# A change to a kernel

A Trainium2 kernel in raw Bass. Each change is traced through the code before it is run; then its result is given, and at the end why.

## The inputs

From the reference program:

~~~python
kernel_name = 'mk_recurrent_d2_jaxref_r8_d492d1'
~~~

The reference program's inputs, by name, type and shape:

~~~text
L0_attn_x: float32 [16, 256, 128]
L0_attn_A: float32 [64, 64]
L0_attn_Bw: float32 [64, 128]
L0_attn_Bb: float32 [64]
L0_attn_Cw: float32 [128, 64]
L0_attn_Cb: float32 [128]
L0_attn_Dw: float32 [128, 128]
L0_attn_Db: float32 [128]
L0_attn_W_ih: float32 [384, 128]
L0_attn_b_ih: float32 [384]
L0_attn_W_hh: float32 [384, 128]
L0_attn_b_hh: float32 [384]
L0_attn_proj_w: float32 [128, 128]
L0_attn_proj_b: float32 [128]
L0_attn_gate_w: float32 [2, 128]
L0_attn_gate_b: float32 [2]
L0_ffn_Wr: float32 [128, 8]
L0_ffn_W1: float32 [8, 128, 512]
L0_ffn_b1: float32 [8, 512]
L0_ffn_W2: float32 [8, 512, 128]
L0_ffn_b2: float32 [8, 128]
L1_attn_wq: float32 [1024, 128]
L1_attn_bq: float32 [1024]
L1_attn_wk: float32 [1024, 128]
L1_attn_bk: float32 [1024]
L1_attn_wv: float32 [1024, 128]
L1_attn_bv: float32 [1024]
L1_attn_wo: float32 [128, 1024]
L1_attn_bo: float32 [128]
L1_ffn_router_w: float32 [160, 128]
L1_ffn_expert_bias: float32 [160]
L1_ffn_w_gate: float32 [160, 64, 128]
L1_ffn_w_down: float32 [160, 128, 64]
L1_ffn_w_gate_shared: float32 [64, 128]
L1_ffn_w_down_shared: float32 [128, 64]
~~~

## The kernel

This version passes the check below. Parts that the changes do not touch are left out, as marked.

~~~python
from contextlib import ExitStack
import numpy as np
import concourse.bass as bass
from concourse import mybir
ALU = mybir.AluOpType
ACT = mybir.ActivationFunctionType
F32 = mybir.dt.float32
BF16 = mybir.dt.bfloat16
I32 = mybir.dt.int32
F32R = mybir.dt.float32r
U8 = mybir.dt.uint8
AX_X = mybir.AxisListType.X
P = 128
B, T = 16, 256
NTOK = B * T
NT = NTOK // P
NG = NTOK // 512
E0, F0 = 8, 512
FC = F0 // P
CAP0 = int(NTOK * 1.25 / E0)
SLOTS0 = 2 * CAP0 * E0
UNITS0 = 2 * CAP0 // 256
STEPS_MOE = UNITS0 * E0 * 4
STEPS_BEFORE = 40
STEPS_RESIDENT = 0
EPS = 1e-5
HEADS, HD = 16, 64
PAIRS = HEADS // 2
E1, TOPK1, F1 = 160, 8, 64
SLOT_TILES = -(-(NTOK * TOPK1 // P + E1 // 2) // 8) * 8
SLOTS = SLOT_TILES * P
NBODY = SLOT_TILES // 8
HB = B // 2
class Count:
    def __init__(self, sem):
        self.sem, self.n = sem, 0
    def raised_by(self, ins):
        self.n += 1
        ins.then_inc(self.sem, 1)
        return self.n
def build(nc, x, gin_w, half_w, misc_w, cols, rows, b2, w1, b1, w2,
          attn_w, attn_cols, attn_rows, router, router_row, w_gate, w_down, shared_gate, shared_down,
          jcols, sel_w, iotas, out):
    with ExitStack() as ctx:
        def sb(name, shape, dt=F32):
            return ctx.enter_context(nc.sbuf_tensor(name, shape, dt))
        def bank(name):
            return ctx.enter_context(nc.psum_tensor(name, [P, 512], F32))
        def sem(name):
            return ctx.enter_context(nc.semaphore(name))
# ... lines 51 to 66 left out
        def sb(name, shape, dt=F32, stack=layer0):
            return stack.enter_context(nc.sbuf_tensor(name, shape, dt))
# ... lines 69 to 83 left out
        slots0_xT = sb("slots0_xT", [P, 256])
        slots0_y = sb("slots0_y", [P, 2, P])
        second = sb("second", [P, NT, P])
        slot_to = sb("slot_to", [P, NT, 2], I32)
# ... lines 88 to 96 left out
        zg = sb("zg", [P, 16])
        omz = sb("omz", [P, 16])
        newn = sb("newn", [P, 16])
        scr = hist_g[:, :, :].rearrange("p b t -> p (b t)")
        scr2 = hist_s[:, :, :].rearrange("p b t -> p (b t)")
        layer0.close()
        def sb(name, shape, dt=F32):
            return ctx.enter_context(nc.sbuf_tensor(name, shape, dt))
        def under(name, before, shape, dt):
            with ExitStack() as stack:
                if before:
                    stack.enter_context(nc.sbuf_tensor(name + "_before", [P, before], F32))
                return stack.enter_context(nc.sbuf_tensor(name, shape, dt))
        w_high1 = under("w_high1", NTOK, [P, 2 * HEADS * HD], F32R)
        gate1 = sb("gate1", [P, E1 * F1])
        down_stack = ExitStack()
        down1 = down_stack.enter_context(nc.sbuf_tensor("down1", [P, E1 // 2, P], F32))
        down_stack.close()
        comb = sb("comb", [P, NT, E1])
        place = sb("place", [P, NT, E1])
        w_high0 = under("w_high0", NTOK // 2, [P, 2 * HEADS * HD], F32R)
        att = sb("att", [P, NT, P])
        chosen = att[:, :, :].rearrange("p n d -> p (n d)")[:, 0:NT * E1 // 2].bitcast(BF16) \
            .rearrange("p (n e) -> p n e", e=E1)
        att_flat = att[:, :, :].rearrange("p n d -> p (n d)")
        w_qk_high = [w_high0[:, :], w_high1[:, :]]
        hsT = gate1[:, 0:NTOK]
        w_low = under("w_low", 0, [P, 2 * HEADS * HD], F32R)
        aw = sb("aw", [P, 4, HEADS * HD])
        acols = sb("acols", [P, 2, PAIRS])
        arows = sb("arows", [P, HEADS * HD + P])
        sg_w = sb("sg_w", [P, F1])
        sd_w = sb("sd_w", [F1, P])
        place8 = sb("place8", [P, NT, TOPK1])
        slot = sb("slot", [P, NT, TOPK1], I32)
        w8 = sb("w8", [P, NT, TOPK1])
        top8 = sb("top8", [P, NT, TOPK1])
        pair_row = sb("pair_row", [1, 4 * P], U8)
        edge = sb("edge", [P, SLOT_TILES])
        iota = sb("iota", [P, P + E1 // 2])
        slot_iota, pair_iota = iota[:, 0:P], iota[:, P:P + E1 // 2]
        jcol = sb("jcol", [P, 4])
        tile_e = sb("tile_e", [P, 4])
        tile_edge = sb("tile_edge", [P, 4])
        tile_u8 = sb("tile_u8", [P, 4], U8)
        rows_g = sb("rows_g", [P, 16, P])
        small = rows_g[:, :, :].rearrange("p n d -> p (n d)")
        rT = small[:, 0:E1]
        cnt_f, cnt_inc, cnt_even, first_odd = (small[:, E1 + E1 // 2 * k:E1 + E1 // 2 * (k + 1)] for k in range(4))
        sel_f = small[:, E1:E1 + 63]
        cnt_i = small[:, 3 * E1:3 * E1 + E1 // 2].bitcast(I32)
        rrow, offs = small[0:1, 4 * E1:5 * E1], small[:, 5 * E1:6 * E1]
        junk = small[:, 6 * E1:8 * E1].rearrange("p (k e) -> p k e", e=E1)
        par_row = small[:, 8 * E1:8 * E1 + 4 * P]
        bias_b = par_row[0:65, 0:E1 // 2].bitcast(BF16)
        bf = small[:, 8 * E1 + 4 * P:].bitcast(BF16)
        upper_b, ones_b, sel_b, tile_tot = bf[:, 0:P], bf[:, P:2 * P], bf[:, 2 * P:2 * P + 63], bf[0:NT, 320:320 + E1]
        attn_stack = ExitStack()
        def sb(name, shape, dt=F32, stack=attn_stack):
            return stack.enter_context(nc.sbuf_tensor(name, shape, dt))
        xb = sb("xb", [P, 2 * P])
        xr = sb("xr", [P, 2, T], F32R)
        qT = sb("qT", [P, 2, 2, T], F32R)
        kT = sb("kT", [P, 2, 2, T], F32R)
        v_sb = sb("v_sb", [P, 2, 2, P])
        probs = sb("probs", [P, 2, 2, T])
        probsT = sb("probsT", [P, 2, 2, T])
        negmax = sb("negmax", [P, 2, 2])
        sums = sb("sums", [P, 4, 2, 2])
        rsums = sb("rsums", [P, 2, 2])
        ctx_sb = sb("ctx_sb", [P, 2, P])
        ctxT = sb("ctxT", [P, 2 * P])
        attn_stack.close()
        def sb(name, shape, dt=F32):
            return ctx.enter_context(nc.sbuf_tensor(name, shape, dt))
        slots_x = sb("slots_x", [P, 2, 512])
        slots_xT = sb("slots_xT", [P, 2, 512])
        hid = sb("hid", [P, 2, 512])
        hidT = sb("hidT", [P, 2, 512])
        own = rows_g[:, 8:16, :].rearrange("p (h s) d -> p h (s d)", h=2)
        slots_y = sb("slots_y", [P, 2, 512])
        ps_rec = [bank("ps_rec0"), bank("ps_rec1")]
        ps_up = [bank("ps_up0"), bank("ps_up1")]
        ps_y = ctx.enter_context(nc.psum_tensor("ps_y", [P, 2, 512], F32))
        ps_t = [bank("ps_t0"), bank("ps_t1")]
        ps_r, ps_n, ps_zv, ps_rows = ps_rec[0], ps_rec[1], ps_t[0], ps_t[1]
        ps_qk, ps_v, ps_s, ps_ctx, ps_o = ps_rec[0], ps_rec[1], ps_up, ps_t[0], ps_t[1]
        x_loaded = [sem(f"x_loaded{c}") for c in range(4)]
        consts_loaded = sem("consts_loaded")
        w1_loaded = [sem("w1_loaded0"), sem("w1_loaded1")]
        w2_loaded = [sem("w2_loaded0"), sem("w2_loaded1")]
        dve_done = sem("dve_done")
        centred = sem("centred")
        squared = sem("squared")
        var_ready = sem("var_ready")
        std_ready = sem("std_ready")
        xn_ready = sem("xn_ready")
        turned = sem("turned")
        xnT_ready = sem("xnT_ready")
        gin_mm = sem("gin_mm")
        gin_act = sem("gin_act")
        gin_dve = sem("gin_dve")
        biases_ready = sem("biases_ready")
        bias_rows = sem("bias_rows")
        zeros_ready = sem("zeros_ready")
        logits_ready = sem("logits_ready")
        shifted = sem("shifted")
        exps_ready = sem("exps_ready")
        onehot_ready = sem("onehot_ready")
        ranks_ready = sem("ranks_ready")
        slots0_ready = sem("slots0_ready")
        zeroed0 = sem("zeroed0")
        first_scaled = sem("first_scaled")
        scattered0 = [sem("scattered0_even"), sem("scattered0_odd")]
        gathered0 = [sem("rows0_gathered_even"), sem("rows0_gathered_odd")]
        rnn_ready = sem("rnn_ready")
        ssm_ready = sem("ssm_ready")
        r_done = sem("r_done")
        n_done = sem("n_done")
        zv_done = sem("zv_done")
        thr_ready = sem("thr_ready")
        thzv_ready = sem("thzv_ready")
        sumn_ready = sem("sumn_ready")
        cand_ready = sem("cand_ready")
        x0_in = sem("x0_in")
        x0_turned = sem("x0_turned")
        x0T_ready = sem("x0T_ready")
        y0_out = sem("y0_out")
        y0_stored = sem("y0_stored")
        up_ready = sem("up_ready")
        gelu_ready = sem("gelu_ready")
        down_done = sem("down_done")
        dve_step = sem("dve_step")
        silu_th = sem("silu_th")
        acc_final = sem("acc_final")
        y_ready = sem("y_ready")
        y_scaled = sem("y_scaled")
        y_used = sem("y_used")
        x1_ready = sem("x1_ready")
        stored = sem("stored")
        table_ready = sem("table_ready")
        attn_loaded = sem("attn_loaded")
        experts_loaded = sem("experts_loaded")
        probs1_mm = sem("probs1_mm")
        probs1_ready = sem("probs1_ready")
        chosen_ready = sem("chosen_ready")
        counts_mm = sem("counts_mm")
        tot_ready = sem("tot_ready")
        place_mm = sem("place_mm")
        place_ready = sem("place_ready")
        slots_ready = sem("slots_ready")
        scattered = [sem("scattered_even"), sem("scattered_odd")]
        zeroed = sem("zeroed")
        table_stored = sem("table_stored")
        table_loaded = sem("table_loaded")
        bias_split = sem("bias_split")
        top_found = sem("top_found")
        marked = sem("marked")
        place_read = sem("place_read")
        xb_ready = sem("xb_ready")
        wq_scaled = sem("wq_scaled")
        w_split = sem("w_split")
        xr_high = sem("xr_high")
        xr_ready = sem("xr_ready")
        qk_high = sem("qk_high")
        q_mm = sem("q_mm")
        qk_ready = sem("qk_ready")
        v_mm = sem("v_mm")
        v_ready = sem("v_ready")
        scores_done = sem("scores_done")
        max_ready = sem("max_ready")
        exp_done = sem("exp_done")
        tr_done = sem("tr_done")
        pt_copied = [sem("pt_copied0"), sem("pt_copied1")]
        pv_done = sem("pv_done")
        normed = sem("normed")
        ctxt_done = sem("ctxt_done")
        ctxT_ready = sem("ctxT_ready")
        out_done = sem("out_done")
        o_evicted = sem("o_evicted")
        weights_done = sem("weights_done")
        acc1_used = sem("acc1_used")
        own_ready = sem("own_ready")
        shared_mm = sem("shared_mm")
        shared_ready = sem("shared_ready")
        shared_y = sem("shared_y")
        y1_ready = sem("y1_ready")
        y1_silu = sem("y1_silu")
        y1_done = sem("y1_done")
        gathered = [sem(f"gathered{i}") for i in range(16)]
        x_in, x_turned, xT_ready, up1_done, silu1_done, h_turned, hT_ready, down1_done, y_out, y_stored = (
            [sem(f"{name}{h}") for h in range(2)] for name in
            ("x_in", "x_turned", "xT_ready", "up1_done", "silu1_done", "h_turned", "hT_ready",
             "down1_done", "y_out", "y_stored"))
        recip_done = sem("recip_done")
        xs_dram = nc.dram_tensor("xs_dram", (SLOTS, P), F32, kind="Internal").ap()
        ys_dram = nc.dram_tensor("ys_dram", (SLOTS, P), F32, kind="Internal").ap()
        xs0_dram = nc.dram_tensor("xs0_dram", (SLOTS0 + 2 * NTOK, P), F32, kind="Internal").ap()
        ys0_dram = nc.dram_tensor("ys0_dram", (SLOTS0 + P, P), F32, kind="Internal").ap()
        pair_dram = nc.dram_tensor("pair_dram", (4 * P,), U8, kind="Internal").ap()
        par_dram = nc.dram_tensor("par_dram", (4 * P,), F32, kind="Internal").ap()
        block = ctx.enter_context(nc.Block())
        @block.sync
        def _(sp):
            xd = x.rearrange("(n p) d -> p n d", p=P)
            for c in range(4):
                sp.dma_start(x_tok[:, 8 * c:8 * c + 8, :], xd[:, 8 * c:8 * c + 8, :]).then_inc(x_loaded[c], 16)
            sp.wait_ge(zeros_ready, 1)
            with sp.Fori(0, SLOTS0 // 1024) as i:
                sp.dma_start(xs0_dram[bass.ds(i * 1024, 1024), :].rearrange("(p r) d -> p (r d)", p=P), zeros[:, :]) \
                    .then_inc(zeroed0, 16)
            sp.dma_start(ys0_dram[SLOTS0:, :], zeros[:, 0:P]).then_inc(zeroed0, 16)
            with sp.Fori(0, SLOTS // 1024) as i:
                sp.dma_start(xs_dram[bass.ds(i * 1024, 1024), :].rearrange("(p r) d -> p (r d)", p=P), zeros[:, :]) \
                    .then_inc(zeroed, 16)
            def load_unit(g):
                sp.dma_start(slots0_x[:, :, :], xs0_dram[bass.ds(g * 256, 256), :].rearrange("(s p) d -> p s d", p=P)) \
                    .then_inc(x0_in, 16)
            for k in range(2):
                sp.wait_ge(scattered0[k], 16 * NT)
            load_unit(0)
            sp.sem_inc(y0_stored, 16)
            with sp.Fori(0, UNITS0 * E0) as g:
                sp.wait_ge(x0_turned, g + 1)
                load_unit((g + 1) % (UNITS0 * E0))
                sp.wait_ge(y0_out, g + 2)
                sp.dma_start(ys0_dram[bass.ds(g * 256, 256), :].rearrange("(s p) d -> p s d", p=P),
                             slots0_y[:, :, :]).then_inc(y0_stored, 16)
            sp.wait_ge(x1_ready, NG)
            sp.wait_ge(x0_in, 16 * (UNITS0 * E0 + 1))
            for dst, src in ((rT, router), (rrow, router_row), (sg_w[:, :], shared_gate),
                             (sd_w[:, :], shared_down), (aw[:, :, :], attn_w.rearrange("p (k n) -> p k n", k=4)),
                             (acols[:, :, :], attn_cols.rearrange("p (k n) -> p k n", k=2)),
                             (arows[:, :], attn_rows.partition_broadcast(P)), (jcol[:, :], jcols),
                             (sel_f, sel_w), (iota[:, :], iotas)):
                sp.dma_start(dst, src).then_inc(attn_loaded, 16)
            sp.dma_start(gate1[:, :], w_gate).then_inc(experts_loaded, 16)
            sp.wait_ge(table_ready, 2)
            sp.dma_start(pair_dram.rearrange("(p c) -> p c", p=P), tile_u8[:, :]).then_inc(table_stored, 16)
            sp.dma_start(par_dram.rearrange("(p c) -> p c", p=P), tile_edge[:, :]).then_inc(table_stored, 16)
            sp.wait_ge(table_stored, 32)
            sp.dma_start(pair_row[:, :], pair_dram.rearrange("(a n) -> a n", a=1)).then_inc(table_loaded, 16)
            sp.dma_start(par_row, par_dram.partition_broadcast(P)).then_inc(table_loaded, 16)
            sp.wait_ge(weights_done, 2 * 128)
            sp.dma_start(down1[:, :, :], w_down.rearrange("p (k n) -> p k n", n=P)).then_inc(experts_loaded, 16)
            def load_slots(it, h):
                sp.dma_start(slots_x[:, h, :].rearrange("p (s d) -> p s d", d=P),
                             xs_dram[bass.ds(it * 1024 + h * 512, 512), :].rearrange("(s p) d -> p s d", p=P)) \
                    .then_inc(x_in[h], 16)
            for k in range(2):
                sp.wait_ge(scattered[k], 16 * NT * TOPK1 // 2)
            sp.wait_ge(o_evicted, HB)
            for h in range(2):
                load_slots(0, h)
                sp.wait_ge(x_turned[h], 1)
                load_slots(1, h)
                sp.sem_inc(y_stored[h], 16)
            with sp.Fori(0, NBODY) as it:
                for h in range(2):
                    sp.wait_ge(x_turned[h], it + 2)
                    load_slots((it + 2) % NBODY, h)
                for h in range(2):
                    sp.wait_ge(y_out[h], it + 2)
                    sp.dma_start(ys_dram[bass.ds(it * 1024 + h * 512, 512), :].rearrange("(s p) d -> p s d", p=P),
                                 slots_y[:, h, :].rearrange("p (s d) -> p s d", d=P)).then_inc(y_stored[h], 16)
            outd = out.rearrange("(n p) d -> p n d", p=P)
            for g in range(NG):
                sp.wait_ge(y1_done, g + 1)
                sp.dma_start(outd[:, 4 * g:4 * g + 4, :], x_tok[:, 4 * g:4 * g + 4, :]).then_inc(stored, 16)
            sp.wait_ge(stored, 16 * NG)
            sp.wait_ge(zeroed, 16 * (SLOTS // 1024))
            for h in range(2):
                sp.wait_ge(x_in[h], 16 * (NBODY + 2))
                sp.wait_ge(y_stored[h], 16 * (NBODY + 1))
        @block.gpsimd
        def _(pool):
            nc.gpsimd.memset(zeros[:, :], 0.0).then_inc(zeros_ready, 1)
            def load_expert(e):
                pool.dma_start(w1_sb[:, e % 2, :], w1[e]).then_inc(w1_loaded[e % 2], 16)
                pool.dma_start(w2_sb[:, e % 2, :, :], w2[e].rearrange("(c p) d -> p c d", p=P)) \
                    .then_inc(w2_loaded[e % 2], 16)
            load_expert(0)
            load_expert(1)
            pool.wait_ge(slots0_ready, 1)
            pool.wait_ge(zeroed0, 16 * (SLOTS0 // 1024 + 1))
            pool.wait_ge(rnn_ready, STEPS_RESIDENT + 1)
            for n in range(NT):
                for k in range(2):
                    if n:
                        pool.wait_ge(scattered0[k], 16 * n)
                    nc.gpsimd.indirect_dma_start(xs0_dram, bass.IndirectOffsetOnAxis(ap=slot_to[:, n, k:k + 1], axis=0),
                                                 xn_tok[:, n, :], None).then_inc(scattered0[k], 16)
            for e in range(2, E0):
                pool.wait_ge(down_done, 4 * UNITS0 * (e - 1))
                load_expert(e)
            for k in range(2):
                pool.wait_ge(scattered0[k], 16 * NT)
            pool.wait_ge(y0_stored, 16 * (UNITS0 * E0 + 1))
            pool.wait_ge(rnn_ready, STEPS_BEFORE + STEPS_MOE + STEPS_RESIDENT + 1)
            for n in range(NT):
                for k, dst in enumerate((xn_tok, second)):
                    if n:
                        pool.wait_ge(gathered0[k], 16 * n)
                    nc.gpsimd.indirect_dma_start(dst[:, n, :], None, ys0_dram,
                                                 bass.IndirectOffsetOnAxis(ap=slot_from[:, n, k:k + 1], axis=0)) \
                        .then_inc(gathered0[k], 16)
            pool.wait_ge(slots_ready, 1)
            pool.wait_ge(zeroed, 16 * (SLOTS // 1024))
            for n in range(NT):
                for k in range(TOPK1):
                    if n or k >= 2:
                        pool.wait_ge(scattered[k % 2], 16 * (n * (TOPK1 // 2) + k // 2))
                    nc.gpsimd.indirect_dma_start(xs_dram, bass.IndirectOffsetOnAxis(ap=slot[:, n, k:k + 1], axis=0),
                                                 xn_tok[:, n, :], None).then_inc(scattered[k % 2], 16)
            for h in range(2):
                pool.wait_ge(y_stored[h], 16 * (NBODY + 1))
            for i in range(NT * TOPK1):
                if i >= 16:
                    pool.wait_ge(acc1_used, i - 15)
                if i >= 2:
                    pool.wait_ge(gathered[(i - 2) % 16], 16 * ((i - 2) // 16 + 1))
                nc.gpsimd.indirect_dma_start(rows_g[:, i % 16, :], None, ys_dram,
                                             bass.IndirectOffsetOnAxis(
                                                 ap=slot[:, i // TOPK1, i % TOPK1:i % TOPK1 + 1], axis=0)) \
                    .then_inc(gathered[i % 16], 16)
        @block.scalar
        def _(act):
            act.dma_start(misc[:, :], misc_w).then_inc(consts_loaded, 16)
            act.dma_start(ginw[:, :], gin_w).then_inc(consts_loaded, 16)
            act.dma_start(halfw[:, :], half_w).then_inc(consts_loaded, 16)
            act.dma_start(cols_sb[:, :], cols).then_inc(consts_loaded, 16)
            act.dma_start(rows_sb[:, :], rows).then_inc(consts_loaded, 16)
            act.dma_start(b2_sb[:, :], b2.partition_broadcast(P)).then_inc(consts_loaded, 16)
            act.dma_start(b1_sb[:, :], b1).then_inc(consts_loaded, 16)
            def layer_norm(layer, scratch):
                for c in range(4):
                    act.wait_ge(centred, 4 * layer + c + 1)
                    nc.scalar.activation(scratch[:, 1024 * c:1024 * c + 1024],
                                         xn_tok[:, 8 * c:8 * c + 8, :].rearrange("p n d -> p (n d)"),
                                         ACT.Square).then_inc(squared, 1)
                act.wait_ge(var_ready, layer + 1)
                nc.scalar.activation(ln_std[:, :], ln_sq[:, :], ACT.Sqrt, bias=eps_col[:, :], scale=1.0 / P) \
                    .then_inc(std_ready, 1)
            layer_norm(0, scr2)
            for g in range(NG):
                act.wait_ge(turned, g + 1)
                nc.scalar.copy(xnT[:, 512 * g:512 * g + 512], ps_t[g % 2][:, :]).then_inc(xnT_ready, 1)
                if g == 0:
                    act.wait_ge(biases_ready, 1)
                for k in range(2):
                    act.wait_ge(gin_mm, 4 * g + k + 1)
                    nc.scalar.activation(gin[:, k, 2 * g:2 * g + 2, :],
                                         ps_up[k][:, :].rearrange("p (b t) -> p b t", b=2),
                                         ACT.Identity, bias=gin_bias[:, k:k + 1]).then_inc(gin_act, 1)
            act.wait_ge(shifted, 1)
            nc.scalar.activation(scr[:, 0:256], scr[:, 0:256], ACT.Exp).then_inc(exps_ready, 1)
            nc.scalar.activation(gate[:, :, :], gate[:, :, :], ACT.Tanh, scale=0.5).then_inc(exps_ready, 1)
            def step(t):
                act.wait_ge(r_done, t + 1)
                nc.scalar.activation(th_r[:, :], ps_r[:, 0:16], ACT.Tanh, scale=0.5).then_inc(thr_ready, 1)
                act.wait_ge(zv_done, t + 1)
                nc.scalar.activation(th_zv[:, :, :].rearrange("p k b -> p (k b)"), ps_zv[:, 0:32], ACT.Tanh,
                                     scale=0.5).then_inc(thzv_ready, 1)
                act.wait_ge(sumn_ready, t + 1)
                nc.scalar.activation(cand[:, :], sumn[:, :], ACT.Tanh, scale=0.5).then_inc(cand_ready, 1)
            def rows_out(g):
                act.wait_ge(x0_turned, g + 1)
                nc.scalar.copy(slots0_xT[:, :], ps_rows[:, 0:256]).then_inc(x0T_ready, 1)
            def unit(e, g):
                for j, chunks in enumerate(((0,), (1, 2), (3,), ())):
                    step(STEPS_BEFORE + g * 4 + j)
                    for c in chunks:
                        act.wait_ge(up_ready, g * 4 + c + 1)
                        if c >= 2:
                            act.wait_ge(down_done, g * 4 + c - 1)
                        nc.scalar.activation(h_sb[:, c % 2, :], ps_up[c % 2][:, 0:256], ACT.Gelu,
                                             bias=b1_sb[:, bass.ds(e * 4 + c, 1)]).then_inc(gelu_ready, 1)
                rows_out(g + 1)
            act.wait_ge(consts_loaded, 16 * 7)
            nc.scalar.activation(h_sb[:, 0, 0:16], ident[:, 0:16], ACT.Gelu)
            with act.Fori(0, STEPS_BEFORE // 4) as u:
                for j in range(4):
                    step(u * 4 + j)
            rows_out(0)
            with act.Fori(0, E0) as e:
                with act.Fori(0, UNITS0) as i:
                    unit(e, e * UNITS0 + i)
            with act.Fori((STEPS_BEFORE + STEPS_MOE) // 4, T // 4) as u:
                for j in range(4):
                    step(u * 4 + j)
            for n in range(NT):
                act.wait_ge(y_ready, n + 1)
                nc.scalar.mul(gin[:, 1, n // 2, 128 * (n % 2):128 * (n % 2) + 128], ps_up[n % 2][:, 0:128],
                              gate[:, n, 0:1]).then_inc(y_scaled, 1)
            for c in range(4):
                act.wait_ge(acc_final, c + 1)
                nc.scalar.activation(gin[:, 0, :, :].rearrange("p b t -> p (b t)")[:, 1024 * c:1024 * c + 1024],
                                     xn_tok[:, 8 * c:8 * c + 8, :].rearrange("p n d -> p (n d)"), ACT.Tanh, scale=0.5) \
                    .then_inc(silu_th, 1)
            layer_norm(1, att_flat)
            for g in range(NG):
                act.wait_ge(turned, NG + g + 1)
                nc.scalar.copy(xnT[:, 512 * g:512 * g + 512], ps_t[g % 2][:, :]).then_inc(xnT_ready, 1)
            act.wait_ge(attn_loaded, 16 * 10)
            nc.scalar.mul(acols[:, 0, :], acols[:, 0, :], HD ** -0.5).then_inc(wq_scaled, 1)
            nc.scalar.mul(aw[:, 0, :], aw[:, 0, :], HD ** -0.5).then_inc(wq_scaled, 1)
            for n in range(NT):
                act.wait_ge(probs1_mm, n + 1)
                nc.scalar.activation(comb[:, n, :], ps_rec[n % 2][:, 0:E1], ACT.Sigmoid).then_inc(probs1_ready, 1)
            def copy_inputs(b, x):
                nc.scalar.activation(xb[:, :], xnT[:, bass.ds((b % B) * T, T)], ACT.Identity).then_inc(xb_ready, 1)
            def inputs_high(b, x):
                nc.scalar.activation(xr[:, 0, :], xnT[:, bass.ds((b % B) * T, T)], ACT.Identity).then_inc(xr_high, 1)
            def qk_out(p, j, x, waits):
                act.wait_ge(q_mm, p + 1 + x)
                if waits:
                    act.wait_ge(scores_done, p * 2 - 2)
                nc.scalar.activation(qT[:, j % 2, 0, :], ps_qk[:, 0:T], ACT.Identity, bias=acols[:, 0, j:j + 1])
                nc.scalar.activation(kT[:, j % 2, 0, :], ps_qk[:, T:2 * T], ACT.Identity, bias=acols[:, 1, j:j + 1]) \
                    .then_inc(qk_high, 1)
            def probs_out(h, waits):
                act.wait_ge(tr_done, h + 1)
                if waits:
                    act.wait_ge(pv_done, h - 1)
                nc.scalar.copy(probsT[:, 1, :, :].rearrange("p c t -> p (c t)"), ps_y[:, 1, :]) \
                    .then_inc(pt_copied[1], 1)
            def ctx_out(p, waits):
                act.wait_ge(ctxt_done, p + 1)
                if waits:
                    act.wait_ge(out_done, p)
                nc.scalar.copy(ctxT[:, :], ps_v[:, T:2 * T]).then_inc(ctxT_ready, 1)
# ... lines 528 to 571 left out
            def xT_out(it, h):
                act.wait_ge(x_turned[h], it + 1)
                nc.scalar.copy(slots_xT[:, h, :], ps_rec[h][:, :]).then_inc(xT_ready[h], 1)
            def silu(it, h):
                act.wait_ge(up1_done[h], it + 1)
                act.wait_ge(h_turned[h], it + 1)
                nc.scalar.activation(hid[:, h, :], ps_up[h][:, :], ACT.Silu).then_inc(silu1_done[h], 1)
# ... lines 579 to 601 left out
            def turn(g, layer=0):
                pe.wait_ge(xn_ready, 4 * layer + g // 2 + 1)
                if g >= 2:
                    pe.wait_ge(xnT_ready, NG * layer + g - 1)
                for s in range(4):
                    last = nc.tensor.transpose(ps_t[g % 2][:, 128 * s:128 * s + 128], xn_tok[:, 4 * g + s, :], ident)
                last.then_inc(turned, 1)
# ... lines 609 to 629 left out
            def keep_warm(n):
                for _ in range(n):
                    nc.tensor.matmul(ps_y[:, 1, :], warm_b[:, 0:P], warm_b[:, 0:512], start=True, stop=True)
            def input_r(t):
                nc.tensor.matmul(ps_r[:, 0:16], ident, gin[:, 0, :, t], start=True, stop=False, skip_group_check=True)
            def input_zv(t):
                nc.tensor.matmul(ps_zv[:, 0:32], ident, gin[:, 1:3, :, t], start=True, stop=False,
                                 skip_group_check=True)
# ... lines 638 to 658 left out
            def turn_rows(g):
                pe.wait_ge(x0_in, 16 * (g + 1))
                if not isinstance(g, int):
                    pe.wait_ge(x0T_ready, g)
                for s in range(2):
                    last = nc.tensor.transpose(ps_rows[:, P * s:P * s + P], slots0_x[:, s, :], ident)
                last.then_inc(x0_turned, 1)
            def up(g, ep, wbuf, j):
                if j == 0:
                    pe.wait_ge(x0T_ready, g + 1)
                    pe.wait_ge(w1_loaded[wbuf], 16 * (ep + 1))
                if j >= 2:
                    pe.wait_ge(gelu_ready, g * 4 + j - 1)
                nc.tensor.matmul(ps_up[j % 2][:, 0:256], w1_sb[:, wbuf, P * j:P * j + P], slots0_xT[:, :],
                                 start=True, stop=True).then_inc(up_ready, 1)
            def down(g, ep, wbuf, j):
                pe.wait_ge(gelu_ready, g * 4 + j + 1)
                if j == 0:
                    pe.wait_ge(w2_loaded[wbuf], 16 * (ep + 1))
                    pe.wait_ge(y0_out, g + 1)
                for s in range(2):
                    last = nc.tensor.matmul(ps_y[:, 0, P * s:P * s + P], h_sb[:, j % 2, P * s:P * s + P],
                                            w2_sb[:, wbuf, j, :], start=(j == 0 and s == 0), stop=(j == 3),
                                            skip_group_check=True)
                last.then_inc(down_done, 1)
            def unit(g, ep, wbuf):
                def last_early():
                    down(g, ep, wbuf, 2)
                    turn_rows(g + 1)
                t = STEPS_BEFORE + g * 4
                step(t, lambda: up(g, ep, wbuf, 0), lambda: up(g, ep, wbuf, 1))
                step(t + 1, lambda: up(g, ep, wbuf, 2), lambda: down(g, ep, wbuf, 0))
                step(t + 2, lambda: up(g, ep, wbuf, 3), lambda: down(g, ep, wbuf, 1))
                step(t + 3, last_early, lambda: down(g, ep, wbuf, 3))
# ... lines 693 to 757 left out
            def three_passes(dst, left, right):
                for k, (a_, b_) in enumerate(((0, 0), (0, 1), (1, 0))):
                    last = nc.tensor.matmul(dst, left[a_], right[b_], start=(k == 0), stop=(k == 2))
                return last
            def qk_mm(b, j, p, x):
                if not (isinstance(p, int) and p == 0):
                    pe.wait_ge(qk_ready, p + x)
                if j == 0:
                    pe.wait_ge(xr_ready, b + 1 + x)
                for k in range(2):
                    cols_k = slice(HEADS * HD * k + P * j, HEADS * HD * k + P * j + P)
                    last = three_passes(ps_qk[:, T * k:T * k + T],
                                        (w_qk_high[x][:, cols_k],
                                         w_low[:, cols_k]),
                                        (xr[:, 0, :], xr[:, 1, :]))
                last.then_inc(q_mm, 1)
            def v_mm_(b, j, p, x, ctx_before):
                pe.wait_ge(xb_ready, b + 1 + x)
                if not (isinstance(p, int) and p == 0):
                    pe.wait_ge(v_ready, p + x)
                if ctx_before:
                    pe.wait_ge(ctxT_ready, p - 2)
                for i in range(2):
                    last = nc.tensor.matmul(ps_v[:, P * i:P * i + P], xb[:, P * i:P * i + P],
                                            aw[:, 2, P * j:P * j + P], start=True, stop=True)
                last.then_inc(v_mm, 1)
            def both_scores(j):
                for i in range(2):
                    for k, (a_, b_) in enumerate(((0, 0), (0, 1), (1, 0))):
                        for a in range(2):
                            rows_a = slice(HD * a, HD * a + HD)
                            last = nc.tensor.matmul(ps_s[a][:, T * i:T * i + T],
                                                    qT[rows_a, j % 2, a_, P * i:P * i + P], kT[rows_a, j % 2, b_, :],
                                                    start=(k == 0), stop=(k == 2))
                            if i == 1 and k == 2:
                                last.then_inc(scores_done, 1)
            def turn_probs(h, p, a, waits):
                pe.wait_ge(exp_done, h * 2 + 2)
                if waits:
                    pe.wait_ge(pt_copied[a], p)
                for kc in range(2):
                    for i in range(2):
                        last = nc.tensor.transpose(ps_y[:, a, T * kc + P * i:T * kc + P * i + P],
                                                   probs[:, a, i, P * kc:P * kc + P], ident)
                last.then_inc(tr_done, 1)
            def values(h, p, j, a, x, waits):
                pe.wait_ge(pt_copied[a], p + 1)
                pe.wait_ge(v_ready, p + 1 + x)
                if a == 0 and waits:
                    pe.wait_ge(normed, p)
                for i in range(2):
                    for kc in range(2):
                        last = nc.tensor.matmul(ps_ctx[:, P * i + HD * a:P * i + HD * a + HD],
                                                probsT[:, a, kc, P * i:P * i + P],
                                                v_sb[:, j % 2, kc, HD * a:HD * a + HD],
                                                start=(kc == 0), stop=(kc == 1))
                last.then_inc(pv_done, 1)
            def turn_ctx(p, last_v):
                pe.wait_ge(normed, p + 1)
                pe.wait_ge(v_ready, last_v)
                for i in range(2):
                    last = nc.tensor.transpose(ps_v[:, T + P * i:T + P * i + P], ctx_sb[:, i, :], ident)
                last.then_inc(ctxt_done, 1)
            def project(p, j, b_out):
                pe.wait_ge(ctxT_ready, p + 1)
                if j == 0 and b_out is not None:
                    pe.wait_ge(o_evicted, b_out)
                for i in range(2):
                    last = nc.tensor.matmul(ps_o[:, P * i:P * i + P], ctxT[:, P * i:P * i + P],
                                            aw[:, 3, P * j:P * j + P], start=(j == 0 and i == 0), stop=(j == PAIRS - 1),
                                            skip_group_check=True)
                last.then_inc(out_done, 1)
# ... lines 830 to 875 left out
            def turn_slots(it, h):
                pe.wait_ge(x_in[h], 16 * (it + 1))
                if not isinstance(it, int):
                    pe.wait_ge(xT_ready[h], it)
                for s in range(4):
                    last = nc.tensor.transpose(ps_rec[h][:, P * s:P * s + P], slots_x[:, h, P * s:P * s + P], ident)
                last.then_inc(x_turned[h], 1)
            def turn_hidden(it, h):
                pe.wait_ge(silu1_done[h], it + 2)
                for s in range(4):
                    last = nc.tensor.transpose(ps_y[:, h, P * s:P * s + P], hid[:, h, P * s:P * s + P], ident)
                last.then_inc(h_turned[h], 1)
# ... lines 888 to 936 left out
        def _(dve):
            steps = Count(dve_done)
            def chain(ins):
                dve.wait_ge(dve_done, steps.raised_by(ins))
            def across(col, shape):
                return col.unsqueeze(len(shape) - 1).to_broadcast(shape)
            V = nc.vector
# ... lines 944 to 981 left out
            def s3(a, k):
                return scr[:, a:a + NT * k].rearrange("p (n e) -> p n e", e=k)
# ... lines 984 to 1062 left out
            def unit(e, g):
                for j in range(4):
                    step(STEPS_BEFORE + g * 4 + j)
                dve.wait_ge(down_done, g * 4 + 4)
                dve.wait_ge(y0_stored, 16 * (g + 1))
                V.tensor_tensor(slots0_y[:, :, :], ps_y[:, 0, 0:256].rearrange("p (s d) -> p s d", d=P),
                                b2_sb[:, bass.ds(e * P, P)].unsqueeze(1).to_broadcast([P, 2, P]), ALU.add) \
                    .then_inc(y0_out, 1)
# ... lines 1071 to 1125 left out
            def mark(n):
                dve.wait_ge(top_found, n + 1)
                V.match_replace(out=place[:, n, :], in_to_replace=top8[:, n, :], in_values=comb[:, n, :],
                                imm_value=-1.0).then_inc(marked, 1)
# ... lines 1130 to 1155 left out
            def placed(n):
                dve.wait_ge(place_read, n + 1)
                V.tensor_tensor(place[:, n, :], place[:, n, :], chosen[:, n, :], ALU.mult).then_inc(place_ready, 1)
            def places_of(n):
                dve.wait_ge(place_ready, n + 1)
                return V.max(place8[:, n, :], place[:, n, :])
# ... lines 1162 to 1180 left out
            chain(V.tensor_scalar(tile_e[:, :], tile_e[:, :], float(E1 // 2 - 1), None, ALU.min))
            V.tensor_copy(tile_u8[:, :], tile_e[:, :]).then_inc(table_ready, 1)
            for c in range(4):
                last = V.scalar_tensor_tensor(out=junk[:, c % 2, 0:E1 // 2], in0=pair_iota, scalar=tile_e[:, c:c + 1],
                                              in1=first_odd, op0=ALU.is_equal, op1=ALU.mult,
                                              accum_out=tile_edge[:, c:c + 1])
                chain(last)
            V.scalar_tensor_tensor(out=tile_edge[:, :], in0=jcol[:, :], scalar=-float(P), in1=tile_edge[:, :],
                                   op0=ALU.mult, op1=ALU.add).then_inc(table_ready, 1)
            chain(V.tensor_reduce(ln_sum[:, :], top8[:, :, :], AX_X, ALU.add))
            chain(V.tensor_scalar(ln_sum[:, :], ln_sum[:, :], 1e-9, None, ALU.add))
            chain(V.reciprocal(ln_mean[:, :], ln_sum[:, :]))
            def weights_of(n, k):
                if not (isinstance(n, int) and n == 0 and k < 2):
                    dve.wait_ge(weights_done, n * TOPK1 + k - 1)
                V.scalar_tensor_tensor(out=junk[:, k % 2, :], in0=place[:, n, :], scalar=place8[:, n, k:k + 1],
                                       in1=comb[:, n, :], op0=ALU.is_equal, op1=ALU.mult,
                                       accum_out=w8[:, n, k:k + 1]).then_inc(weights_done, 1)
            def add_row(m, t4, k):
                n = m * 4 + t4
                dve.wait_ge(gathered[(t4 % 2) * 8 + k], 16 * (m * 2 + t4 // 2 + 1))
                row = rows_g[:, (t4 % 2) * 8 + k, :]
                if k == 0:
                    V.tensor_scalar(xn_tok[:, n, :], row, w8[:, n, 0:1], None, ALU.mult).then_inc(acc1_used, 1)
                else:
                    dve.wait_ge(acc1_used, m * 32 + t4 * 8 + k)
                    V.scalar_tensor_tensor(out=xn_tok[:, n, :], in0=row, scalar=w8[:, n, k:k + 1],
                                           in1=xn_tok[:, n, :], op0=ALU.mult, op1=ALU.add).then_inc(acc1_used, 1)
            def inputs_low(b, x):
                dve.wait_ge(xr_high, b + 1 + x)
                V.tensor_tensor(xr[:, 1, :], xnT[:, bass.ds((b % B) * T, T)], xr[:, 0, :].bitcast(F32), ALU.subtract) \
                    .then_inc(xr_ready, 1)
            def qk_low(p, j, x):
                dve.wait_ge(qk_high, p + 1 + x)
                for k, dst in enumerate((qT, kT)):
                    last = V.scalar_tensor_tensor(out=dst[:, j % 2, 1, :], in0=ps_qk[:, T * k:T * k + T],
                                                  scalar=acols[:, k, j:j + 1], in1=dst[:, j % 2, 0, :].bitcast(F32),
                                                  op0=ALU.add, op1=ALU.subtract)
                last.then_inc(qk_ready, 1)
            def values_out(p, j, x, waits):
                dve.wait_ge(v_mm, p + 1 + x)
                if waits:
                    dve.wait_ge(pv_done, p * 2 - 2)
                V.tensor_tensor(v_sb[:, j % 2, :, :], ps_v[:, 0:2 * P].rearrange("p (i d) -> p i d", i=2),
                                arows[:, P * j:P * j + P].unsqueeze(1).to_broadcast([P, 2, P]), ALU.add) \
                    .then_inc(v_ready, 1)
            def probs_out(h, waits):
                dve.wait_ge(tr_done, h + 1)
                if waits:
                    dve.wait_ge(pv_done, h - 1)
                V.tensor_copy(probsT[:, 0, :, :].rearrange("p c t -> p (c t)"), ps_y[:, 0, :]).then_inc(pt_copied[0], 1)
            def normalise(p, j, waits):
                dve.wait_ge(pv_done, p * 2 + 2)
                V.reciprocal(rsums[:, :, :], sums[:, j % 4, :, :]).then_inc(recip_done, 1)
                dve.wait_ge(recip_done, p + 1)
                if waits:
                    dve.wait_ge(ctxt_done, p)
                V.tensor_tensor(ctx_sb[:, :, :].rearrange("p i (a d) -> p (i a) d", a=2),
                                ps_ctx[:, 0:2 * P].rearrange("p (k d) -> p k d", k=4),
                                rsums[:, :, :].rearrange("p i a -> p (i a)").unsqueeze(2).to_broadcast([P, 4, HD]),
                                ALU.mult).then_inc(normed, 1)
            def output_out(b):
                dve.wait_ge(out_done, b * PAIRS + PAIRS)
                V.tensor_tensor(att[:, bass.ds(b * 2, 2), :], ps_o[:, 0:2 * P].rearrange("p (i d) -> p i d", i=2),
                                arows[:, HEADS * HD:].unsqueeze(1).to_broadcast([P, 2, P]), ALU.add) \
                    .then_inc(o_evicted, 1)
            def attend(b, x, first):
                for j in range(PAIRS):
                    p = b * PAIRS + j
                    for a in range(2):
                        dve.wait_ge(scores_done, p * 2 + a + 1)
                        V.tensor_reduce(negmax[:, a, :], ps_s[a][:, :].rearrange("p (i t) -> p i t", i=2), AX_X,
                                        ALU.max, negate=True).then_inc(max_ready, 1)
                    for k in range(4):
                        if x == 0:
                            weights_of(b * 4 + j // 2, j % 2 * 4 + k)
                        else:
                            add_row(b - HB, j // 2, j % 2 * 4 + k)
                    probs_out(p * 2, not (first and j == 0))
                    qk_low(p + 1, (j + 1) % PAIRS, x)
                    if j == PAIRS - 2:
                        inputs_low(b + 1, x)
                    values_out(p + 1, (j + 1) % PAIRS, x, not (first and j == 0))
                    if j == 1 and not first:
                        output_out(b - 1)
                    if not (first and j == 0):
                        normalise(p - 1, (j - 1) % PAIRS, not (first and j == 1))
            def attend_half(b0, x):
                inputs_low(b0, x)
                qk_low(b0 * PAIRS, 0, x)
                values_out(b0 * PAIRS, 0, x, False)
                attend(b0, x, True)
                with dve.Fori(b0 + 1, b0 + HB) as b:
                    attend(b, x, False)
                p = (b0 + HB) * PAIRS
                normalise(p - 1, (p - 1) % PAIRS, True)
                output_out(b0 + HB - 1)
            attend_half(0, 0)
            dve.wait_ge(weights_done, NT * TOPK1)
            chain(V.tensor_tensor(w8[:, :, :], w8[:, :, :], across(ln_mean[:, :], [P, NT, TOPK1]), ALU.mult))
            chain(V.tensor_scalar(w8[:, :, :], w8[:, :, :], 2.5, None, ALU.mult))
            dve.wait_ge(table_loaded, 32)
            chain(V.tensor_copy(edge[0:F1, :], par_row[0:F1, 0:SLOT_TILES]))
            chain(V.tensor_scalar(edge[F1:P, :], par_row[F1:P, 0:SLOT_TILES], -1.0, 0.5, ALU.mult, ALU.add))
            dve.sem_inc(y_out[1], 1)
            with dve.Fori(0, NBODY) as it:
                for h in range(2):
                    V.tensor_tensor(own[:, h, :].rearrange("p (s n) -> p s n", n=P),
                                    slot_iota.unsqueeze(1).to_broadcast([P, 4, P]),
                                    edge[:, bass.ds(it * 8 + h * 4, 4)].unsqueeze(2).to_broadcast([P, 4, P]),
                                    ALU.is_lt).then_inc(own_ready, 1)
                for h in range(2):
                    dve.wait_ge(h_turned[h], it + 2)
                    dve.wait_ge(own_ready, it * 2 + h + 1)
                    V.tensor_tensor(hidT[:, h, :], ps_y[:, h, :], own[:, h, :], ALU.mult).then_inc(hT_ready[h], 1)
                dve.wait_ge(down1_done[1], it + 1)
                dve.wait_ge(y_stored[1], 16 * (it + 1))
                V.tensor_copy(slots_y[:, 1, :], ps_t[1][:, :]).then_inc(y_out[1], 1)
            V.tensor_copy(w_qk_high[1], w_qk_high[0]).then_inc(w_split, 1)
            dve.wait_ge(w_split, 2)
            attend_half(HB, 1)
            for g in range(NG):
                q = slice(4 * g, 4 * g + 4)
                dve.wait_ge(shared_y, g + 1)
                dve.wait_ge(acc1_used, 32 * g + 32)
                V.tensor_tensor(xn_tok[:, q, :], xn_tok[:, q, :],
                                ps_y[:, g % 2, :].rearrange("p (n d) -> p n d", d=P), ALU.add).then_inc(y1_ready, 1)
            for g in range(NG):
                q = slice(4 * g, 4 * g + 4)
                dve.wait_ge(y1_silu, g + 1)
                chain(V.tensor_tensor(xn_tok[:, q, :], xn_tok[:, q, :], att[:, q, :], ALU.mult))
                V.tensor_tensor(x_tok[:, q, :], x_tok[:, q, :], xn_tok[:, q, :], ALU.add).then_inc(y1_done, 1)
def kernel(**inputs):
    import concourse.bacc as _bacc
    from concourse.bass_utils import run_bass_kernel_spmd as _run
    I = {k: np.asarray(v) for k, v in inputs.items()}
    f = np.float32
    def padT(w):
        m = np.zeros((P, P), w.dtype)
        m[:w.shape[1], :w.shape[0]] = w.T
        return m
    wih, whh = I["L0_attn_W_ih"], I["L0_attn_W_hh"]
    gin_w = np.concatenate([wih[0:128].T, wih[128:256].T, padT(I["L0_attn_Bw"]), wih[256:384].T], 1)
    cw = padT(I["L0_attn_Cw"])
    cw[64], cw[65] = I["L0_attn_Cb"], I["L0_attn_Db"]
    half_w = np.concatenate([whh[0:128].T, whh[128:256].T, whh[256:384].T, padT(I["L0_attn_A"]),
                             cw, I["L0_attn_proj_w"].T], 1)
    desc = np.tile(np.arange(8, 0, -1, dtype=f)[None], (P, 1))
    slot_base = np.tile(np.array([e * 2 * CAP0 + k * CAP0 - 1 for k in range(2) for e in range(E0)], f)[None], (P, 1))
    spare = np.array([[SLOTS0 + k * NTOK + n * P + p for n in range(NT) for k in range(2)] for p in range(P)], f)
    misc = np.concatenate([np.eye(P, dtype=f), np.triu(np.ones((P, P), f)), np.ones((P, P), f),
                           I["L0_attn_Dw"].T, desc, I["L0_ffn_Wr"], I["L0_attn_gate_w"].T, slot_base, spare], 1)
    bb = np.zeros((P, 1), f)
    bb[:64, 0] = I["L0_attn_Bb"]
    cols = np.concatenate([I["L0_attn_b_ih"].reshape(3, P).T, I["L0_attn_b_hh"].reshape(3, P).T, bb,
                           np.zeros((P, 1), f)], 1)
    rows = np.concatenate([I["L0_attn_Cb"], I["L0_attn_Db"], I["L0_attn_proj_b"], np.zeros(8, f),
                           I["L0_attn_gate_b"]])[None]
    arrays = {
        "x": I["L0_attn_x"].reshape(NTOK, P), "gin_w": gin_w, "half_w": half_w, "misc_w": misc, "cols": cols,
        "rows": rows, "b2": I["L0_ffn_b2"].reshape(-1), "w1": I["L0_ffn_W1"],
        "b1": I["L0_ffn_b1"].reshape(E0 * FC, P).T, "w2": I["L0_ffn_W2"],
        "attn_w": np.concatenate([I["L1_attn_wq"].T, I["L1_attn_wk"].T, I["L1_attn_wv"].T,
                                  I["L1_attn_wo"].T.reshape(PAIRS, P, P).transpose(1, 0, 2).reshape(P, -1)], 1),
        "attn_cols": np.concatenate([I["L1_attn_bq"].reshape(PAIRS, P).T, I["L1_attn_bk"].reshape(PAIRS, P).T], 1),
        "attn_rows": np.concatenate([I["L1_attn_bv"], I["L1_attn_bo"]]),
        "router": I["L1_ffn_router_w"].T, "router_row": I["L1_ffn_expert_bias"][None],
        "w_gate": I["L1_ffn_w_gate"].transpose(2, 0, 1).reshape(P, -1),
        "w_down": I["L1_ffn_w_down"].reshape(E1 // 2, 2, P, F1).transpose(1, 3, 0, 2).reshape(P, -1),
        "shared_gate": I["L1_ffn_w_gate_shared"].T, "shared_down": I["L1_ffn_w_down_shared"].T,
        "jcols": np.arange(4 * P, dtype=f).reshape(P, 4), "sel_w": np.tile(np.eye(63, dtype=f)[31], (P, 1)),
        "iotas": np.concatenate([np.arange(P, dtype=f)[None] * np.where(np.arange(P) < F1, 1, -1).astype(f)[:, None],
                                 np.tile(np.arange(E1 // 2, dtype=f)[None], (P, 1))], 1),
    }
    arrays = {k: np.ascontiguousarray(v) for k, v in arrays.items()}
    nc = _bacc.Bacc("TRN2", target_bir_lowering=False, num_devices=1)
    aps = {k: nc.dram_tensor(k, v.shape, mybir.dt.from_np(v.dtype), kind="ExternalInput").ap()
           for k, v in arrays.items()}
    out = nc.dram_tensor("out", (NTOK, P), F32, kind="ExternalOutput").ap()
    build(nc, out=out, **aps)
    r = _run(nc, [arrays], core_ids=[0])
    return r.results[0]["out"].reshape(B, T, P)
~~~

## The check

Each version is built for the chip and then run in the instruction-level simulator with its race detector on. The run must end, and the outputs must be finite and agree with the reference within bounds. A version can fail by a data race, a semaphore race, a deadlock, NaN or inf, wrong values, a read of memory that it has not written, or a refusal by the build. The simulator fills memory that was never written with NaN and refuses most reads of bytes that still belong to an earlier tile. The race detector takes semaphore waits and drains, with what follows from them, as order. Queue order serves between TensorE's matmuls and transposes, except in the row-tile case below; on another engine it does not order a compute instruction's write after an earlier compute instruction's read, whatever the distance. It also counts as data races, when nothing orders them, two engines on one PSUM bank and 32-partition quadrant, reads included; two matmuls from different row tiles of one tiling mode into one bank and quadrant; and two Pool instructions in which different Q7 cores both read or both write the same 16 partitions, the cores being counted from each operand's start partition. A wait on an engine's compute instruction covers its earlier compute instructions. Most reads of SBUF or PSUM bytes last written under another tensor's name are refused, padding included.

## Change 1, to the kernel above

~~~diff
--- before.py
+++ after.py
@@ -199,6 +199,7 @@
         biases_ready = sem("biases_ready")
         bias_rows = sem("bias_rows")
         zeros_ready = sem("zeros_ready")
+        paused = sem("paused")
         logits_ready = sem("logits_ready")
         shifted = sem("shifted")
         exps_ready = sem("exps_ready")
@@ -377,6 +378,9 @@
                     .then_inc(w2_loaded[e % 2], 16)
             load_expert(0)
             load_expert(1)
+            pauses = Count(paused)
+            def rest(where):
+                pool.wait_ge(paused, pauses.raised_by(nc.gpsimd.memset(where, 0.0)))
             pool.wait_ge(slots0_ready, 1)
             pool.wait_ge(zeroed0, 16 * (SLOTS0 // 1024 + 1))
             pool.wait_ge(rnn_ready, STEPS_RESIDENT + 1)
@@ -384,6 +388,7 @@
                 for k in range(2):
                     if n:
                         pool.wait_ge(scattered0[k], 16 * n)
+                    rest(slots0_y[:, :, :].rearrange("p s d -> p (s d)"))
                     nc.gpsimd.indirect_dma_start(xs0_dram, bass.IndirectOffsetOnAxis(ap=slot_to[:, n, k:k + 1], axis=0),
                                                  xn_tok[:, n, :], None).then_inc(scattered0[k], 16)
             for e in range(2, E0):
@@ -406,6 +411,7 @@
                 for k in range(TOPK1):
                     if n or k >= 2:
                         pool.wait_ge(scattered[k % 2], 16 * (n * (TOPK1 // 2) + k // 2))
+                    rest(small[:, 1792:2048])
                     nc.gpsimd.indirect_dma_start(xs_dram, bass.IndirectOffsetOnAxis(ap=slot[:, n, k:k + 1], axis=0),
                                                  xn_tok[:, n, :], None).then_inc(scattered[k % 2], 16)
             for h in range(2):
@@ -1283,6 +1289,7 @@
             chain(V.tensor_copy(edge[0:F1, :], par_row[0:F1, 0:SLOT_TILES]))
             chain(V.tensor_scalar(edge[F1:P, :], par_row[F1:P, 0:SLOT_TILES], -1.0, 0.5, ALU.mult, ALU.add))
             dve.sem_inc(y_out[1], 1)
+            dve.wait_ge(paused, NT * (2 + TOPK1))
             with dve.Fori(0, NBODY) as it:
                 for h in range(2):
                     V.tensor_tensor(own[:, h, :].rearrange("p (s n) -> p s n", n=P),
~~~

### Trace

1. The diff, hunk by hunk.
   - Hunk 1 adds the semaphore `paused`.
   - Hunk 2 adds `pauses = Count(paused)` and `rest(where)`: a Pool memset to 0.0, then a Pool wait on its increment.
   - Hunk 3 calls `rest` on `slots0_y` (256 fp32 columns) before each layer-0 scatter.
   - Hunk 4 calls `rest` on `small[:, 1792:2048]` before each layer-1 scatter.
   - Hunk 5 makes DVE wait for `paused` >= `NT * (2 + TOPK1)` before the `own` loop.

2. Semaphore supply. The printed list holds under 200 names, and the Trainium skill's overview gives 256 per NeuronCore; some of them are reserved. One more likely fits. `paused` takes no SBUF, and both targets are existing tensors.

3. Counts. `NT` = 4096/128 = 32. The first loop calls `rest` 32*2 = 64 times, giving values 1 to 64. The second calls it 32*8 = 256 times, giving 65 to 320. The DVE threshold is 32*(2+8) = 320, exactly the last value. `raised_by` returns 1 on the first trip, 65 on the first layer-1 trip and 320 on the last. Both are Python loops, so the host counter matches the machine. Only Pool increments, and each increment is awaited before the next, so no wait can be met by a different increment.

4. Operand legality. Pool writes SBUF fp32 on 128 partitions from partition 0; no PSUM is touched. `slots0_y` rearranged as "p s d -> p (s d)" is contiguous. `small` has 16*128 = 2048 columns, so 1792:2048 ends exactly at its edge. Successive memsets cover the same partitions with the same cores, and `pool.wait_ge(paused, ...)` separates them.

5. Does the memset of `slots0_y` meet the DVE write in `unit`? DVE waits `y0_stored` >= 16*(g+1). For g=0 that 16 comes from `sp.sem_inc(y0_stored, 16)`, which SP reaches only after `sp.wait_ge(scattered0[k], 16 * NT)` for both k. Each of those scatters is issued after Pool has waited for its memset, so memset 64 precedes the increment. Later units, such as g=20, follow. The SP store from `slots0_y` waits for `y0_out` first. Both hazards are ordered.

6. Could `slots0_y` share bytes with something live during that first loop? Its overlays are tensors made after `layer0.close()`; the printed loads into them come after `sp.wait_ge(x1_ready, NG)`, beyond all units. `warm_b` is defined in left-out lines; the existing DVE writes to `slots0_y` run among the same recurrent steps. No printed access conflicts.

7. What lies in `small[:, 1792:2048]`? 8*160 + 512 = 1792, so this is all of `bf`: `upper_b`, `ones_b`, `sel_b` and `tile_tot`. Does a memset erase them before their last use? Pool first passes `pool.wait_ge(slots_ready, 1)`. Slots come from `place8`, which comes from `V.max(place8..., place...)` after `place_ready`, and `placed(n)` waits `place_read`. Rank and total matmuls feed `place`, so their reads of these constants come before the slots. The exact PE and DVE lines that use `bf` and raise `slots_ready` are left out; no printed line uses `bf` later.

8. Table work after the slots. `junk` is 960:1280, `par_row` 1280:1792, `first_odd` 400:480 and `offs` 800:960. The printed DVE lines for `tile_edge`, and SP's load of `par_row`, stop at column 1792. `weights_of` writes only `junk` and `w8`. The memset borders `par_row` without overlapping it.

9. `own` is `rows_g[:, 8:16]`, columns 1024:2048; its h=1 half is 1536:2048 and contains the memset range. DVE writes it in the `NBODY` loop. Without an order a late memset would zero ownership bits, but `dve.wait_ge(paused, NT * (2 + TOPK1))` stands before the Fori and waits for memset 320. It closes the write/write pair; the DVE reads of `own` follow too.

10. Does that new wait make a cycle? Pool reaches 320 after `slots_ready`, `zeroed` and its own `scattered` counts. `slots_ready` is needed for slots computed in routing, before `attend_half(0, 0)`, and `zeroed` comes from SP's early stores. None needs the `own` loop. `dve.sem_inc(y_out[1], 1)` is already issued before the wait.

11. Final gathers. Pool writes `rows_g` rows 14 and 15 by DMA after `y_stored` reaches its final count, and after its own waits on all memsets. The bytes keep the name `rows_g` throughout, so no foreign-name read arises.

12. Weighing. No printed fault stands. The riskiest access is the memset of `small[:, 1792:2048]`: towards `own` it is closed by the DVE wait on 320, and towards the routing constants by `slots_ready`, with unseen reads as the remaining doubt. The version is expected to pass.

Verdict before the run: it passes the check (chance of passing: 85 in 100).

### Result

The version passed the check. It also gave the right result on a Trainium2 chip.

## Why change 1 passed

A near version failed with a data race:

~~~text
RaceCondition: Single-core race (core 0)
WRITE(rows_g) without proper synchronization with prior op WRITE(rows_g) which is Pool instruction #716, but this WRITE is only synchronized with Pool instructions through #136.
Prior Instruction I-2391 :  PL Memset wait:S[scattered_odd]>=2000 out=[dt.float32@rows_g_set+1792:[[2048, 128], [1, 256]]] mode=Const constant=0  update:S[paused]++1
Current Instruction I-11088 : DVE TensorTensor out=[dt.float32@rows_g_set+1536:[[2048, 128], [1, 512]]] in=[dt.float32@iota_set:[[208, 128], [0, 4], [1, 128]], dt.float32@edge_set:R[DVE_tmp_11093][[336, 128], [1, 4], [0, 128]]] op=AluOpType.is_lt  update:S[own_ready]++1
~~~

From that version to this one:

~~~diff
--- before.py
+++ after.py
@@ -1290,4 +1290,5 @@
             chain(V.tensor_scalar(edge[F1:P, :], par_row[F1:P, 0:SLOT_TILES], -1.0, 0.5, ALU.mult, ALU.add))
             dve.sem_inc(y_out[1], 1)
+            dve.wait_ge(paused, NT * (2 + TOPK1))
             with dve.Fori(0, NBODY) as it:
                 for h in range(2):
~~~

The change could most easily have broken where `rest(small[:, 1792:2048])` clears columns that DVE also writes. `own` is `rows_g[:, 8:16, :]`, columns 1024 to 2048 of `small`. Its h=1 half is 1536 to 2048, so it contains all 256 memset columns.

Pool and DVE run unsynchronised. The first DVE write of `own` waits for no slot load, so the `scattered` waits on SP do not order it after the memsets. The added `dve.wait_ge(paused, NT * (2 + TOPK1))` does: 32*10 = 320, the last of 64 + 256 memset increments.

The near version lacks only that line. Its message names a Pool memset at offset 1792, 256 wide, and the DVE `is_lt` write at offset 1536, 512 wide, synchronised only through Pool #136 while the memset is #716. The memset's `scattered_odd` wait of 2000 is 16*125, which is n=31, k=3, or `paused` value 316. The wait for 320 covers it.

The rule is the check's: semaphore waits give order between engines. The Trainium skill's architecture page also calls unsynced concurrent access to the same memory a real hazard. In the code, a late memset could clear ownership bits in the first trip before `hidT` uses them (not run). The first-loop memsets of `slots0_y` are ordered before the first DVE write by SP's `scattered0` waits and `sp.sem_inc(y0_stored, 16)`.

The trace in hindsight. The forecast was right. Step 9 decided it: it found the overlap of the memset range with the h=1 half of `own` and named the DVE wait as the closing line; the near version's message shows exactly that pair. Step 3's recount holds: 64 + 256 = 320.

Steps 6, 7 and 10 rested partly on left-out lines: other uses of `slots0_y` bytes, the reads of `upper_b`, `ones_b`, `sel_b` and `tile_tot`, and where `slots_ready` is raised. The pass settles these for the check: no race, no wrong values and no deadlock. The separate chip run gave the right result, which does not prove every ordering there.

To carry over. When a new Pool write targets part of a shared scratch tensor, compute its columns against every later view of that tensor, here `own` in `rows_g`, and check that the other engine's first write is ordered after the last of the new writes, here by a wait for its count.
